# A change to a kernel

A Trainium2 kernel in Tile. Each change is traced through the code before it is run; then its result is given, and at the end why.

## The inputs

From the reference program:

~~~python
kernel_name = 'mk_xattn_ffn_d2_seqx_r4_23f0f0'
~~~

The reference program's inputs, by name, type and shape:

~~~text
x: float32 [2, 1024, 256]
ctx_1024: float32 [2, 64, 256]
L0_xattn_Wq: float32 [256, 512]
L0_xattn_Wk: float32 [256, 512]
L0_xattn_Wv: float32 [256, 512]
L0_xattn_Wo: float32 [512, 256]
L0_xattn_bo: float32 [256]
L0_ffn_W1: float32 [8, 1024, 256]
L0_ffn_b1: float32 [8, 1024]
L0_ffn_W2: float32 [8, 256, 1024]
L0_ffn_b2: float32 [8, 256]
L1_xattn_Wq: float32 [256, 256]
L1_xattn_Wk: float32 [256, 256]
L1_xattn_Wv: float32 [256, 256]
L1_xattn_Wo: float32 [256, 256]
L1_ffn_gamma_x: float32 [256]
L1_ffn_gamma_slot: float32 [256]
L1_ffn_slot_embeds: float32 [8, 128, 256]
L1_ffn_w1: float32 [256, 1024]
L1_ffn_w2: float32 [1024, 256]
~~~

## The kernel

This version passes the check below. Parts that the changes do not touch are left out, as marked.

~~~python
from contextlib import ExitStack
import concourse.bass as bass
import concourse.tile as tile
from concourse import mybir
from concourse.bass import ds, ts
from concourse.masks import make_identity
from concourse._compat import with_exitstack
FP = mybir.dt.float32
AF = mybir.ActivationFunctionType
ALU = mybir.AluOpType
AX = mybir.AxisListType
PSUM = bass.MemoryType.PSUM
P = 128
B = 2
S = 1024
D = 256
DC = D // P
NK = 64
QT = 4
QN = QT * P
NQ = B * S // QN
LN_EPS = 1e-5
RMS_EPS = 1e-12
H0, DH0, WIN, KJ = 8, 64, 4, 16
C0 = H0 * DH0 // P
NBW = B * WIN
NG, FF = 8, 1024
OC = FF // P
GN = B * S // NG
H1, DH1 = 16, 16
C1 = H1 * DH1 // P
NPR = 4
NSLOT = 1024
EC = NSLOT // P
ST = S // P
XW = D + 2
@with_exitstack
def tile_kernel(
    ctx: ExitStack,
    tc: tile.TileContext,
    x: bass.AP,
# ... lines 42 to 55 left out
    slots_in: bass.AP,
    m1: bass.AP,
    m2: bass.AP,
    out: bass.AP,
):
    nc = tc.nc
    const = ctx.enter_context(tc.tile_pool(name="const", bufs=1))
    stat = ctx.enter_context(tc.tile_pool(name="stat", bufs=4))
    psum = ExitStack()
    ps = [
        psum.enter_context(tc.tile_pool(name=f"ps_{i}", bufs=4, space=PSUM)) for i in range(2)
    ]
    def bank(name, side=0):
        return ps[side].tile([P, 512], FP, tag="bank", name=name)
    ident = const.tile([P, P], FP, name="ident")
    make_identity(nc, ident)
    ones = const.tile([P, P], FP, name="ones")
    nc.gpsimd.memset(ones, 1.0)
    p_half = const.tile([P, QT], FP, name="p_half")
    nc.gpsimd.memset(p_half, 0.5)
    m_half = const.tile([P, QT], FP, name="m_half")
    nc.gpsimd.memset(m_half, -0.5)
    xq = [const.tile([P, QT, D], FP, name=f"x{q}") for q in range(NQ)]
    sm_in = const.tile([P, NG * OC + 2 * DC], FP, name="sm_in")
    b1s = sm_in[:, 0 : NG * OC].rearrange("p (g c) -> p g c", g=NG)
    gxs = sm_in[:, NG * OC :].rearrange("p (c k) -> p c k", k=2)
    gx, gs = gxs[:, :, 0], gxs[:, :, 1]
    ggx = const.tile([P, DC], FP, name="ggx")
    parity = const.tile([P, 2], FP, name="parity")
    nc.vector.tensor_reduce(
        parity,
        ident.rearrange("p (hp e d) -> p e hp d", e=2, d=DH1),
        AX.XY,
        ALU.add,
    )
    seT = const.tile([P, DC, NSLOT], FP, name="seT")
    def rows(ap, p=P):
        return ap.rearrange("(c p) n -> p c n", p=p)
    def moments(xt, name):
        st = stat.tile([P, QT, 6], FP, tag="bn", name=f"bn_{name}")
        mv = stat.tile([P, QT, 2], FP, tag="mv", name=f"mv_{name}")
        for t in range(QT):
            nc.vector.bn_stats(st[:, t, :], xt[:, t, :])
            nc.vector.bn_aggr(mv[:, t, :], st[:, t, :])
        rstd = stat.tile([P, QT], FP, tag="rstd", name=f"rstd_{name}")
        nc.gpsimd.tensor_scalar(rstd, mv[:, :, 1], LN_EPS, None, ALU.add)
        nc.gpsimd.tensor_tensor(rstd, rstd, m_half, ALU.pow)
        return mv, rstd
    def transposed(src, dst, name, side=0):
        for c in range(DC):
            pt = bank(f"pt_{name}_{c}", side)
            for t in range(QT):
                nc.tensor.transpose(pt[:, ts(t, P)], src[:, t, ts(c, P)], ident)
            nc.any.tensor_copy(dst[:, c, :], pt)
    with (
        tc.tile_pool(name="w1p", bufs=1, side="right") as w1p,
        tc.tile_pool(name="ln", bufs=2, side="right") as lnp,
    ):
        wq1s = w1p.tile([P, DC, D], FP, name="wq1s")
        wk1s = w1p.tile([P, DC, D], FP, name="wk1s")
        wv1s = w1p.tile([P, DC, D], FP, name="wv1s")
        wo1s = w1p.tile([P, DC, D], FP, name="wo1s")
        se = w1p.tile([P, EC, D], FP, name="se")
        cps = w1p.tile([P, DC * (2 * B + 1) * NK], FP, name="cps")
        ctxd = cps[:, 0 : DC * 2 * B * NK].rearrange("p (c b e s) -> p c b e s", c=DC, b=B, e=2)
        pes = cps[:, DC * 2 * B * NK :].rearrange("p (c s) -> p c s", c=DC)
        def layernorm(xt, name, side=0):
            mv, rstd = moments(xt, name)
            hn = lnp.tile([P, QT, D], FP, tag="hn", name=f"hn_{name}")
            for t in range(QT):
                nc.vector.tensor_scalar(
                    hn[:, t, :], xt[:, t, :], mv[:, t, 0:1], rstd[:, t : t + 1],
                    ALU.subtract, ALU.mult,
                )
            hT = lnp.tile([P, DC, QN], FP, tag="hT", name=f"hT_{name}")
            transposed(hn, hT, name, side)
            return hT
        wide = ExitStack()
        wff = wide.enter_context(tc.tile_pool(name="wff", bufs=3))
        ffc = wide.enter_context(tc.tile_pool(name="ffc", bufs=1))
        weights = {}
        def load_group(g, parts=1):
            w1g = wff.tile([P, OC, D], FP, tag="w1g", name=f"w1g_{g}")
            w2g = wff.tile([P, OC, D], FP, tag="w2g", name=f"w2g_{g}")
            for i in range(parts):
                c = ts(i, OC // parts)
                for t_, w_ in ((w1g, w1), (w2g, w2T)):
                    nc.sync.dma_start(
                        out=t_[:, c, :],
                        in_=w_[g].rearrange("(p c) n -> p c n", c=OC)[:, c, :],
                    )
            weights[g] = (w1g, w2g)
        b2z = ffc.tile([P, NG, D], FP, name="b2z")
        bo_bc = ffc.tile([P, D], FP, name="bo_bc")
        mts, bss = [], []
        def product(g):
# ... lines 152 to 164 left out
            mt = ffc.tile([P, DC, D], FP, name=f"mt_{g}")
# ... lines 166 to 188 left out
        def bias(g):
            pb = bank(f"pbs_{g}", 1)
            nc.tensor.matmul(pb[:, 0:D], lhsT=ones, rhs=b2z[:, g, :], start=True, stop=True)
            bs = ffc.tile([P, D], FP, name=f"bs_{g}")
            nc.any.tensor_copy(bs, pb[:, 0:D])
            bss.append(bs)
        def feed_forward(q):
            hT = layernorm(xq[q], f"f0_{q}")
            for i in range(QN // GN):
                g = q * (QN // GN) + i
                xg = xq[q][:, ts(i, 2), :]
                nc.gpsimd.tensor_tensor(
                    xg, xg, bss[g].unsqueeze(1).to_broadcast([P, 2, D]), ALU.add
                )
                po = bank(f"po_{g}")
                for t in range(2):
                    for dc in range(DC):
                        nc.tensor.matmul(
                            po[:, ts(t, D)],
                            lhsT=hT[:, dc, ds(i * GN + t * P, P)],
                            rhs=mts[g][:, dc, :],
                            start=(dc == 0),
                            stop=(dc == DC - 1),
                        )
                nc.vector.tensor_tensor(
                    xg, xg, po.rearrange("p (t d) -> p t d", t=2), ALU.add
                )
        def load_layer1():
            for t_, s_ in (
                (wk1s, wk1T), (wv1s, wv1T), (wq1s, wq1T), (wo1s, wo1T), (se, slots_in),
            ):
                nc.sync.dma_start(out=t_, in_=rows(s_))
        with tc.tile_pool(name="p0", bufs=1) as p0, tc.tile_pool(name="a0", bufs=2) as a0:
            wk0s = p0.tile([P, DC, H0 * DH0], FP, name="wk0s")
            wv0s = p0.tile([P, DC, H0 * DH0], FP, name="wv0s")
            wq0s = p0.tile([P, C0, D], FP, name="wq0s")
            wo0s = p0.tile([P, C0, D], FP, name="wo0s")
            xr = x.rearrange("(q t p) d -> q p t d", t=QT, p=P)
            nc.scalar.dma_start(out=cps, in_=cp)
            nc.scalar.dma_start(out=sm_in, in_=small)
            nc.scalar.dma_start(out=bo_bc, in_=bo0.partition_broadcast(P))
            nc.gpsimd.memset(b2z, 0.0)
            nc.scalar.dma_start(out=b2z[0:1], in_=b2.unsqueeze(0))
            nc.sync.dma_start(out=wk0s, in_=rows(wk0))
            nc.sync.dma_start(out=wv0s, in_=rows(wv0))
            load_group(0, 4)
            nc.sync.dma_start(out=wq0s, in_=rows(wq0T))
            nc.sync.dma_start(out=xq[0], in_=xr[0])
            load_group(1)
            nc.sync.dma_start(out=wo0s, in_=rows(wo0))
            nc.sync.dma_start(out=xq[1], in_=xr[1])
            load_group(2)
            for q in range(2, NQ):
                nc.sync.dma_start(out=xq[q], in_=xr[q])
            product(0)
            hcT = p0.tile([P, DC, B, NK], FP, name="hcT")
            nc.vector.tensor_tensor(
                hcT,
                ctxd[:, :, :, 0, :],
                pes.unsqueeze(2).to_broadcast([P, DC, B, NK]),
                ALU.add,
            )
            kT = p0.tile([P, C0, P], FP, name="kT")
            vblk = p0.tile([P, C0, NBW, 2, KJ], FP, name="vblk")
            nc.gpsimd.memset(vblk, 0.0)
            nc.gpsimd.tensor_scalar(bo_bc, bo_bc, 1.0 / H0, None, ALU.mult)
            pk = bank("pk0")
            for c in range(C0):
                for dc in range(DC):
                    nc.tensor.matmul(
                        pk[:, ts(c, P)],
                        lhsT=wk0s[:, dc, ts(c, P)],
# ... lines 261 to 282 left out
            wk = p0.tile([P, DC, NBW, H0 * KJ], FP, name="wk")
# ... lines 284 to 300 left out
            vw = p0.tile([P, NBW, D], FP, name="vw")
# ... lines 302 to 318 left out
            def attention0(q):
# ... lines 320 to 330 left out
                NGR = QT * H0
                pscv = psc.rearrange("p (g j) -> p g j", j=KJ)
                mx = stat.tile([P, NGR], FP, tag="mx", name=f"mx_{q}")
                nc.vector.tensor_reduce(mx, pscv, AX.X, ALU.max)
                e_t = a0.tile([P, NGR, KJ], FP, tag="e_t", name=f"e_{q}")
# ... lines 336 to 339 left out
                sm = stat.tile([P, NGR], FP, tag="sm", name=f"sm_{q}")
                nc.vector.tensor_reduce(sm, e_t, AX.X, ALU.add)
                nc.vector.reciprocal(sm, sm)
                at = a0.tile([P, NGR, KJ], FP, tag="at", name=f"at_{q}")
# ... lines 344 to 350 left out
                atT = a0.tile([P, QN], FP, tag="atT", name=f"atT_{q}")
# ... lines 352 to 398 left out
        with (
            tc.tile_pool(name="a1c", bufs=1, side="right") as a1c,
            tc.tile_pool(name="a1", bufs=2, side="right") as a1,
        ):
            def norm_slots():
                sq = a1c.tile([P, D], FP, name="sq")
                sn = a1c.tile([P, EC], FP, name="sn")
                p_half8 = a1c.tile([P, EC], FP, name="p_half8")
                nc.gpsimd.memset(p_half8, 0.5)
                for c in range(EC):
                    nc.scalar.activation(
                        sq, se[:, c, :], AF.Square, accum_out=sn[:, c : c + 1]
                    )
                nc.gpsimd.tensor_tensor(sn, sn, p_half8, ALU.pow)
                nc.vector.tensor_scalar(sn, sn, RMS_EPS, None, ALU.max)
                nc.vector.reciprocal(sn, sn)
                nc.vector.tensor_scalar(sn, sn, float(D) ** 0.5, None, ALU.mult)
                for c in range(EC):
                    nc.vector.tensor_scalar(
                        se[:, c, :], se[:, c, :], sn[:, c : c + 1], None, ALU.mult
                    )
                nc.vector.tensor_tensor(ggx, gx, gs, ALU.mult)
            def turn_slot_rows(dc, h):
                pt = bank(f"pse_{dc}_{h}", 1)
                for c in range(4):
                    nc.tensor.transpose(pt[:, ts(c, P)], se[:, 4 * h + c, ts(dc, P)], ident)
                nc.vector.tensor_scalar(
                    seT[:, dc, ts(h, 512)], pt, ggx[:, dc : dc + 1], None, ALU.mult
                )
            kblk = a1c.tile([P, C1, B, 2, NK], FP, name="kblk")
# ... lines 429 to 447 left out
            vblk1 = a1c.tile([P, B, H1 // 2, 2, DH1], FP, name="vblk1")
# ... lines 449 to 463 left out
            vsum = a1c.tile([P, C1, B], FP, name="vsum")
# ... lines 465 to 482 left out
            def queries(q):
                qTs[q] = a1.tile([P, C1, QN], FP, tag="qT", name=f"qT_{q}")
                for c in range(C1):
                    pq = bank(f"pq_{q}_{c}", 1)
                    for dc in range(DC):
                        nc.tensor.matmul(
                            pq,
                            lhsT=wq1s[:, dc, ts(c, P)],
                            rhs=hTs[q][:, dc, :],
                            start=(dc == 0),
                            stop=(dc == DC - 1),
                        )
                    nc.any.tensor_copy(qTs[q][:, c, :], pq)
            def output(q):
                for i in range(2):
                    pf = bank(f"pf_{q}_{i}", 1)
                    for k in range(2):
                        for c in range(C1):
                            nc.tensor.matmul(
                                pf[:, ts(k, D)],
                                lhsT=oTs[q][:, c, ts(2 * i + k, P)],
                                rhs=wo1s[:, c, :],
                                start=(c == 0),
                                stop=(c == C1 - 1),
                            )
                    xi = xq[q][:, ts(i, 2), :]
                    nc.vector.tensor_tensor(
                        xi, xi, pf.rearrange("p (t d) -> p t d", t=2), ALU.add
                    )
            hTs[0] = layernorm(xq[0], "a1_0", 1)
            queries(0)
            feed_forward(NQ - 1)
            wide.close()
            norm_slots()
            for q in range(NQ):
                b = q * QN // S
                oTs[q] = a1.tile([P, C1, QN], FP, tag="oT", name=f"oT_{q}")
                for c in range(C1):
                    psgs = [bank(f"psg_{q}_{c}_{j}") for j in range(NPR)]
                    for j in range(NPR):
                        r = ds(32 * j, 32)
                        nc.tensor.matmul(
                            psgs[j],
                            lhsT=kblk[r, c, b].rearrange("p e s -> p (e s)"),
                            rhs=qTs[q][r, c, :],
                            start=True,
                            stop=True,
                        )
                    sg = a1.tile([P, NPR, QN], FP, tag="sg", name=f"sg_{q}_{c}")
                    for j in range(NPR):
                        nc.scalar.activation(
                            sg[:, j, :], psgs[j], AF.Tanh, scale=0.5 * DH1**-0.5
                        )
                    if c == 0:
                        if q + 1 < NQ:
                            hTs[q + 1] = layernorm(xq[q + 1], f"a1_{q + 1}", 1)
                        if q > 0:
                            output(q - 1)
                            turn_slot_rows(*divmod(q - 1, 2))
                    elif q + 1 < NQ:
                        queries(q + 1)
                    po = bank(f"poT_{q}_{c}", 1)
                    for j in range(NPR):
                        nc.tensor.matmul(
                            po[ds(32 * j, 32), :],
                            lhsT=vblk1[:, b, NPR * c + j].rearrange("p e d -> p (e d)"),
                            rhs=sg[:, j, :],
                            start=True,
                            stop=True,
                        )
                    nc.vector.tensor_scalar(
                        oTs[q][:, c, :], po, 0.5, vsum[:, c, b : b + 1], ALU.mult, ALU.add
                    )
            turn_slot_rows(1, 1)
            output(NQ - 1)
    psum.close()
    ps = [
        ctx.enter_context(
            tc.tile_pool(name=f"pm_{i}", bufs=n, space=PSUM, reuse_waits="tile")
        )
        for i, n in enumerate((4, 2, 2))
    ]
    outr = out.rearrange("(q t p) d -> q p t d", t=QT, p=P)
    QB = NQ // B
    keep = [
        ctx.enter_context(
            tc.tile_pool(name=f"keep_{b}", bufs=1, side=("left", "right")[b], reuse_waits="tile")
        )
        for b in range(B)
    ]
    slp = ctx.enter_context(
        tc.tile_pool(name="slp", bufs=1, side="right", reuse_waits="tile")
    )
    dsp = ExitStack()
    md = dsp.enter_context(tc.tile_pool(name="md", bufs=1, side="right", reuse_waits="tile"))
    work = ExitStack()
    mw = work.enter_context(tc.tile_pool(name="mw", bufs=2, reuse_waits="tile"))
    ctx.enter_context(tc.manual_schedule(engines={mybir.EngineType.Activation}))
    xhs, xhTs = {}, {}
    lgs = [[None] * ST for _ in range(B)]
    ecTs = [[None] * ST for _ in range(B)]
    ecs, rmaxs, zcs, mTs, mbs = {}, {}, {}, {}, {}
    def copy(engine, dst, src):
        if engine == 0:
            nc.scalar.copy(dst, src)
        else:
            nc.vector.tensor_copy(dst, src)
    def norm_tokens(q):
        mv, rstd = moments(xq[q], f"m_{q}")
        f = stat.tile([P, QT], FP, tag="f", name=f"f_{q}")
        nc.gpsimd.tensor_tensor(f, mv[:, :, 1], p_half, ALU.pow)
        nc.vector.tensor_scalar(f, f, float(D) ** 0.5, None, ALU.mult)
        nc.vector.tensor_tensor(f, f, rstd, ALU.mult)
        nc.vector.tensor_scalar(f, f, RMS_EPS, None, ALU.max)
        nc.vector.reciprocal(f, f)
        nc.vector.tensor_tensor(f, f, rstd, ALU.mult)
        nc.vector.tensor_scalar(f, f, float(D) ** 0.5, None, ALU.mult)
        xh = keep[q // QB].tile([P, QT, XW], FP, name=f"xh_{q}")
        nc.gpsimd.memset(xh[:, :, D:XW], 1.0)
        for t in range(QT):
            nc.vector.tensor_scalar(
                xh[:, t, 0:D], xq[q][:, t, :], mv[:, t, 0:1], f[:, t : t + 1],
                ALU.subtract, ALU.mult,
            )
        xhs[q] = xh
    def turn_tokens(q):
        xhT = mw.tile([P, DC, QN], FP, tag="xhT", name=f"xhT_{q}")
        for c in range(DC):
            pt = bank(f"pt_m_{q}_{c}", 1)
            for t in range(QT):
                nc.tensor.transpose(pt[:, ts(t, P)], xhs[q][:, t, ts(c, P)], ident)
            copy(c, xhT[:, c, :], pt)
        xhTs[q] = xhT
    def logits(b, s):
        q, t = b * QB + s // QT, s % QT
        if s == 0:
            zcs[b] = stat.tile([P, ST], FP, tag="zc", name=f"zc_{b}")
            rmaxs[b] = md.tile([P, NSLOT], FP, tag="rmax", name=f"rmax_{b}")
        lg = keep[b].tile([P, NSLOT], FP, tag=f"lg_{s}", name=f"lg_{b}_{s}")
        lgs[b][s] = lg
        for n in range(NSLOT // 512):
            pl = bank(f"pl_{b}_{s}_{n}", 0)
            for dc in range(DC):
                nc.tensor.matmul(
                    pl,
                    lhsT=xhTs[q][:, dc, ts(t, P)],
                    rhs=seT[:, dc, ts(n, 512)],
                    start=(dc == 0),
                    stop=(dc == DC - 1),
                )
            copy(n, lg[:, ts(n, 512)], pl)
        nm = stat.tile([P, 1], FP, tag="nm", name=f"nm_{b}_{s}")
        nc.vector.tensor_reduce(nm, lg, AX.X, ALU.max, negate=True)
        ec = mw.tile([P, NSLOT], FP, tag="ec", name=f"ec_{b}_{s}", bufs=3)
        nc.scalar.activation(ec, lg, AF.Exp, bias=nm, accum_out=zcs[b][:, s : s + 1])
        ecs[b, s] = ec
        if s > 0:
            nc.vector.tensor_tensor(
                rmaxs[b], lgs[b][0] if s == 1 else rmaxs[b], lg, ALU.max
            )
    def turn(b, s):
        ecT = keep[b].tile([P, EC, P], FP, name=f"ecT_{b}_{s}")
        for c4 in range(EC // 4):
            pe = bank(f"pe_{b}_{s}_{c4}", 1)
            for c in range(4):
                nc.tensor.transpose(pe[:, ts(c, P)], ecs[b, s][:, ts(4 * c4 + c, P)], ident)
            copy(c4, ecT[:, ts(c4, 4), :], pe.rearrange("p (c n) -> p c n", c=4))
        ecTs[b][s] = ecT
    def largest(b):
        mT = stat.tile([P, EC], FP, tag="mT", name=f"mT_{b}")
        for h in range(EC // 4):
            pm = bank(f"pm_{b}_{h}", 2)
            for c in range(4):
                nc.tensor.transpose(pm[:, ts(c, P)], rmaxs[b][:, ts(4 * h + c, P)], ident)
            nc.vector.tensor_reduce(
                mT[:, ts(h, 4)], pm.rearrange("p (c n) -> p c n", c=4), AX.X, ALU.max
            )
        dg = mw.tile([P, EC, P], FP, tag="ec", name=f"dg_{b}", bufs=3)
        nc.vector.tensor_tensor(
            dg,
            ident.unsqueeze(1).to_broadcast([P, EC, P]),
            mT.unsqueeze(2).to_broadcast([P, EC, P]),
            ALU.mult,
        )
        mTs[b] = dg
    def spread(b):
        dgf = mTs[b].rearrange("p c n -> p (c n)")
        mb = md.tile([P, NSLOT], FP, tag="mb", name=f"mb_{b}")
        for n in range(NSLOT // 512):
            pb = bank(f"pb_{b}_{n}", 2)
            nc.tensor.matmul(pb, lhsT=ones, rhs=dgf[:, ts(n, 512)], start=True, stop=True)
            copy(n, mb[:, ts(n, 512)], pb)
        mbs[b] = mb
    def less(b, s):
        nc.gpsimd.tensor_tensor(lgs[b][s], lgs[b][s], mbs[b], ALU.subtract)
    def dispatch(b, s):
        nc.scalar.activation(lgs[b][s], lgs[b][s], AF.Exp)
    slTs, prs, pts, sls, hss = {}, {}, {}, {}, {}
    def gather(b, c):
        pz = bank(f"psl_{b}_{c}", 0)
        for s in range(ST):
            nc.tensor.matmul(
                pz[:, 0:XW],
                lhsT=lgs[b][s][:, ts(c, P)],
                rhs=xhs[b * QB + s // QT][:, s % QT, :],
                start=(s == 0),
                stop=(s == ST - 1),
            )
        rz = stat.tile([P, 1], FP, tag="rz", name=f"rz_{b}_{c}")
        nc.vector.reciprocal(rz, pz[:, D : D + 1])
        sl = m12.tile([P, D], FP, tag="sl", name=f"sl_{b}_{c}", bufs=2)
        nc.vector.tensor_scalar(sl, pz[:, 0:D], rz, None, ALU.mult)
        sls[c] = sl
    def turn_slots(b, c):
        if c % 2 == 0:
            pts[c // 2] = bank(f"pst_{b}_{c // 2}", 1)
        pt = pts[c // 2]
        for dc in range(DC):
            nc.tensor.transpose(
                pt[:, ds(dc * 2 * P + (c % 2) * P, P)], sls[c][:, ts(dc, P)], ident
            )
        if c % 2:
            for dc in range(DC):
                nc.vector.tensor_scalar(
                    slTs[b][:, dc, ds((c // 2) * 2 * P, 2 * P)], pt[:, ts(dc, 2 * P)],
                    gx[:, dc : dc + 1], None, ALU.mult,
                )
    def hidden(b, g, fc):
        ph = bank(f"pmh_{b}_{g}_{fc}", 0)
        for dc in range(DC):
            nc.tensor.matmul(
                ph,
                lhsT=m1s[:, dc, ts(fc, P)],
                rhs=slTs[b][:, dc, ts(g, 512)],
                start=(dc == 0),
                stop=(dc == DC - 1),
            )
        if fc % 2 == 0:
            hss[b, g, fc // 2] = keep[b].tile(
                [P, 2, 512], FP, tag=f"lg_{4 * g + fc // 2}", name=f"mh_{b}_{g}_{fc}"
            )
        nc.scalar.activation(hss[b, g, fc // 2][:, fc % 2, :], ph, AF.Gelu)
    def processed(b, g, c2):
        pp = bank(f"pp_{b}_{g}_{c2}", 2)
        for k in range(2):
            for fc in range(OC):
                nc.tensor.matmul(
                    pp[:, ts(k, D)],
                    lhsT=hss[b, g, fc // 2][:, fc % 2, ts(2 * c2 + k, P)],
                    rhs=m2s[:, fc, :],
                    start=(fc == 0),
                    stop=(fc == OC - 1),
                )
        nc.vector.tensor_copy(
            prs[b][:, ds(4 * g + 2 * c2, 2), :], pp.rearrange("p (k d) -> p k d", k=2)
        )
    def combine(b, s):
        q, t = b * QB + s // QT, s % QT
        pc = bank(f"pc_{b}_{s}", 0)
        for c in range(EC):
            nc.tensor.matmul(
                pc[:, 0:D],
                lhsT=ecTs[b][s][:, c, :],
                rhs=prs[b][:, c, :],
                start=(c == 0),
                stop=(c == EC - 1),
            )
        nc.vector.scalar_tensor_tensor(
            xq[q][:, t, :], pc[:, 0:D], zcs[b][:, s : s + 1], xq[q][:, t, :],
            ALU.mult, ALU.add,
        )
        nc.sync.dma_start(out=outr[q][:, t, :], in_=xq[q][:, t, :])
    LAG = 2
    norm_tokens(0)
    turn_tokens(0)
    for u in range(B * ST + LAG):
        b, s = divmod(u, ST)
        if u >= LAG:
            turn(*divmod(u - LAG, ST))
        if b < B:
            if s % QT == 1:
                q = u // QT + 1
                if q < NQ:
                    norm_tokens(q)
            logits(b, s)
            if s % QT == 2:
                q = u // QT + 1
                if q < NQ:
                    turn_tokens(q)
        v = u - ST
        if v == 1:
            nc.vector.reciprocal(zcs[0], zcs[0])
            largest(0)
        if v == 2:
            spread(0)
        if 2 <= v < 2 + ST:
            less(0, v - 2)
        if 3 <= v < 3 + ST:
            dispatch(0, v - 3)
    dispatch(0, ST - 1)
    nc.vector.reciprocal(zcs[1], zcs[1])
    largest(1)
    spread(1)
    work.close()
    m12 = ctx.enter_context(tc.tile_pool(name="m12", bufs=1, reuse_waits="tile"))
    m1s = m12.tile([P, DC, FF], FP, name="m1s")
    m2s = m12.tile([P, OC, D], FP, name="m2s")
    nc.sync.dma_start(out=m1s, in_=rows(m1))
    nc.sync.dma_start(out=m2s, in_=rows(m2))
    prp = None
    for b in range(B):
        slTs[b] = slp.tile([P, DC, NSLOT], FP, tag="slT", name=f"slT_{b}")
        for c in range(EC):
            gather(b, c)
            if c > 0:
                turn_slots(b, c - 1)
            if b == 0:
                less(1, c)
                if c > 0:
                    dispatch(1, c - 1)
        if b == 0:
            dispatch(1, ST - 1)
            dsp.close()
            prp = ctx.enter_context(
                tc.tile_pool(name="prp", bufs=1, side="right", reuse_waits="tile")
            )
        prs[b] = prp.tile([P, EC, D], FP, tag="pr", name=f"pr_{b}")
        hidden(b, 0, 0)
        turn_slots(b, EC - 1)
        for fc in range(1, OC):
            hidden(b, 0, fc)
        for fc in range(2):
            hidden(b, 1, fc)
        for c2 in range(2):
            processed(b, 0, c2)
        for fc in range(2, OC):
            hidden(b, 1, fc)
        for c2 in range(2):
            processed(b, 1, c2)
        for s in range(ST):
            combine(b, s)
def kernel(**inputs):
    import numpy as _np
    import concourse.bacc as _bacc
    from concourse.bass_utils import run_bass_kernel_spmd as _run
    a = {k: _np.asarray(v) for k, v in inputs.items()}
    pos = _np.arange(NK, dtype=_np.float32)[:, None]
    denom = _np.power(
        _np.float32(10000.0), 2.0 * _np.arange(D // 2, dtype=_np.float32) / _np.float32(D)
# ... lines 832 to 836 left out
    def by_row(t):
        return t.reshape(DC, P, -1).transpose(1, 0, 2).reshape(P, -1)
# ... lines 839 to 863 left out
    for name, v in laid:
        v = _np.ascontiguousarray(v)
        arrays[f"in_{name}_dram"] = v
        args.append(
            nc.dram_tensor(
# ... lines 869 to 871 left out
    args.append(nc.dram_tensor("out_0_dram", (B * S, D), FP, kind="ExternalOutput").ap())
# ... lines 873 to 877 left out
~~~

## The check

Each version is built for the chip and then run in the instruction-level simulator with its race detector on. The run must end, and the outputs must be finite and agree with the reference within bounds. A version can fail by a data race, a semaphore race, a deadlock, NaN or inf, wrong values, a read of memory that it has not written, or a refusal by the build. The simulator fills memory that was never written with NaN and refuses most reads of bytes that still belong to an earlier tile. Tile gives a tile its slot at its first write; tiles of one tag take their slots in the order in which the code first writes them, while other ready work may be reordered; a deadlock over slots is found when the kernel is built.

## Change 1, to the kernel above

~~~diff
--- before.py
+++ after.py
@@ -21,6 +21,7 @@
 NQ = B * S // QN
 LN_EPS = 1e-5
 RMS_EPS = 1e-12
+BIG = 3.4028234e38
 H0, DH0, WIN, KJ = 8, 64, 4, 16
 C0 = H0 * DH0 // P
 NBW = B * WIN
@@ -61,9 +62,8 @@
     nc = tc.nc
     const = ctx.enter_context(tc.tile_pool(name="const", bufs=1))
     stat = ctx.enter_context(tc.tile_pool(name="stat", bufs=4))
-    psum = ExitStack()
     ps = [
-        psum.enter_context(tc.tile_pool(name=f"ps_{i}", bufs=4, space=PSUM)) for i in range(2)
+        ctx.enter_context(tc.tile_pool(name=f"ps_{i}", bufs=4, space=PSUM)) for i in range(2)
     ]
     def bank(name, side=0):
         return ps[side].tile([P, 512], FP, tag="bank", name=name)
@@ -71,6 +71,8 @@
     make_identity(nc, ident)
     ones = const.tile([P, P], FP, name="ones")
     nc.gpsimd.memset(ones, 1.0)
+    zero = const.tile([P, 1], FP, name="zero")
+    nc.gpsimd.memset(zero, 0.0)
     p_half = const.tile([P, QT], FP, name="p_half")
     nc.gpsimd.memset(p_half, 0.5)
     m_half = const.tile([P, QT], FP, name="m_half")
@@ -107,6 +109,199 @@
             for t in range(QT):
                 nc.tensor.transpose(pt[:, ts(t, P)], src[:, t, ts(c, P)], ident)
             nc.any.tensor_copy(dst[:, c, :], pt)
+    outr = out.rearrange("(q t p) d -> q p t d", t=QT, p=P)
+    QB = NQ // B
+    keep, pools = {}, {}
+    def open_pool(name, **kw):
+        pools[name] = ctx.enter_context(
+            tc.tile_pool(name=name, bufs=1, reuse_waits="tile", **kw)
+        )
+        return pools[name]
+    def open_keep(b):
+        keep[b] = open_pool(f"keep_{b}", side=("left", "right")[b])
+    xhs, xhTs = {}, {}
+    lgs = [[None] * ST for _ in range(B)]
+    ecTs = [[None] * ST for _ in range(B)]
+    ecs, rmaxs, zcs, mTs, mbs = {}, {}, {}, {}, {}
+    def copy(engine, dst, src):
+        if engine == 0:
+            nc.scalar.copy(dst, src)
+        else:
+            nc.vector.tensor_copy(dst, src)
+    def norm_tokens(q):
+        mv, rstd = moments(xq[q], f"m_{q}")
+        f = stat.tile([P, QT], FP, tag="f", name=f"f_{q}")
+        nc.gpsimd.tensor_tensor(f, mv[:, :, 1], p_half, ALU.pow)
+        nc.vector.tensor_scalar(f, f, float(D) ** 0.5, None, ALU.mult)
+        nc.vector.tensor_tensor(f, f, rstd, ALU.mult)
+        nc.vector.tensor_scalar(f, f, RMS_EPS, None, ALU.max)
+        nc.vector.reciprocal(f, f)
+        nc.vector.tensor_tensor(f, f, rstd, ALU.mult)
+        nc.vector.tensor_scalar(f, f, float(D) ** 0.5, None, ALU.mult)
+        xh = keep[q // QB].tile([P, QT, XW], FP, name=f"xh_{q}")
+        nc.gpsimd.memset(xh[:, :, D:XW], 1.0)
+        for t in range(QT):
+            nc.vector.tensor_scalar(
+                xh[:, t, 0:D], xq[q][:, t, :], mv[:, t, 0:1], f[:, t : t + 1],
+                ALU.subtract, ALU.mult,
+            )
+        xhs[q] = xh
+    def turn_tokens(q):
+        xhT = pools["mw"].tile([P, DC, QN], FP, tag="xhT", name=f"xhT_{q}", bufs=2)
+        for c in range(DC):
+            pt = bank(f"pt_m_{q}_{c}", 1)
+            for t in range(QT):
+                nc.tensor.transpose(pt[:, ts(t, P)], xhs[q][:, t, ts(c, P)], ident)
+            copy(c, xhT[:, c, :], pt)
+        xhTs[q] = xhT
+    def logits(b, s):
+        q, t = b * QB + s // QT, s % QT
+        if s == 0:
+            zcs[b] = stat.tile([P, ST], FP, tag="zc", name=f"zc_{b}")
+            rmaxs[b] = pools["md"].tile([P, NSLOT], FP, tag="rmax", name=f"rmax_{b}")
+        lg = keep[b].tile([P, NSLOT], FP, tag=f"lg_{s}", name=f"lg_{b}_{s}")
+        lgs[b][s] = lg
+        nm = stat.tile([P, 2], FP, tag="nm", name=f"nm_{b}_{s}")
+        for n in range(NSLOT // 512):
+            pl = bank(f"pl_{b}_{s}_{n}", 0)
+            for dc in range(DC):
+                nc.tensor.matmul(
+                    pl,
+                    lhsT=xhTs[q][:, dc, ts(t, P)],
+                    rhs=seT[:, dc, ts(n, 512)],
+                    start=(dc == 0),
+                    stop=(dc == DC - 1),
+                )
+            nc.vector.tensor_tensor_reduce(
+                lg[:, ts(n, 512)], pl, zero.to_broadcast([P, 512]), -1.0,
+                BIG if n == 0 else nm[:, 0:1], ALU.add, ALU.min, nm[:, n : n + 1],
+            )
+            rm = rmaxs[b][:, ts(n, 512)]
+            if s == 0:
+                nc.scalar.copy(rm, pl)
+            else:
+                nc.vector.tensor_tensor(rm, rm, pl, ALU.max)
+        ec = pools["mw"].tile([P, NSLOT], FP, tag="ec", name=f"ec_{b}_{s}", bufs=3)
+        nc.scalar.activation(
+            ec, lg, AF.Exp, bias=nm[:, 1:2], scale=-1.0, accum_out=zcs[b][:, s : s + 1]
+        )
+        ecs[b, s] = ec
+    def turn(b, s):
+        ecT = keep[b].tile([P, EC, P], FP, name=f"ecT_{b}_{s}")
+        for c4 in range(EC // 4):
+            pe = bank(f"pe_{b}_{s}_{c4}", 1)
+            for c in range(4):
+                nc.tensor.transpose(pe[:, ts(c, P)], ecs[b, s][:, ts(4 * c4 + c, P)], ident)
+            copy(c4, ecT[:, ts(c4, 4), :], pe.rearrange("p (c n) -> p c n", c=4))
+        ecTs[b][s] = ecT
+    def largest(b):
+        mT = stat.tile([P, EC], FP, tag="mT", name=f"mT_{b}")
+        for h in range(EC // 4):
+            pm = bank(f"pm_{b}_{h}", 1)
+            for c in range(4):
+                nc.tensor.transpose(pm[:, ts(c, P)], rmaxs[b][:, ts(4 * h + c, P)], ident)
+            nc.vector.tensor_reduce(
+                mT[:, ts(h, 4)], pm.rearrange("p (c n) -> p c n", c=4), AX.X, ALU.max
+            )
+        dg = pools["mw"].tile([P, EC, P], FP, tag="ec", name=f"dg_{b}", bufs=3)
+        nc.vector.tensor_tensor(
+            dg,
+            ident.unsqueeze(1).to_broadcast([P, EC, P]),
+            mT.unsqueeze(2).to_broadcast([P, EC, P]),
+            ALU.mult,
+        )
+        mTs[b] = dg
+    def spread(b):
+        dgf = mTs[b].rearrange("p c n -> p (c n)")
+        mb = pools["md"].tile([P, NSLOT], FP, tag="mb", name=f"mb_{b}")
+        for n in range(NSLOT // 512):
+            pb = bank(f"pb_{b}_{n}", 1)
+            nc.tensor.matmul(pb, lhsT=ones, rhs=dgf[:, ts(n, 512)], start=True, stop=True)
+            copy(n, mb[:, ts(n, 512)], pb)
+        mbs[b] = mb
+    def less(b, s):
+        nc.gpsimd.tensor_tensor(lgs[b][s], lgs[b][s], mbs[b], ALU.add)
+    def dispatch(b, s):
+        nc.scalar.activation(lgs[b][s], lgs[b][s], AF.Exp, scale=-1.0)
+    slTs, prs, pts, sls, hss, m12s = {}, {}, {}, {}, {}, []
+    def gather(b, c):
+        pz = bank(f"psl_{b}_{c}", 0)
+        for s in range(ST):
+            nc.tensor.matmul(
+                pz[:, 0:XW],
+                lhsT=lgs[b][s][:, ts(c, P)],
+                rhs=xhs[b * QB + s // QT][:, s % QT, :],
+                start=(s == 0),
+                stop=(s == ST - 1),
+            )
+        rz = stat.tile([P, 1], FP, tag="rz", name=f"rz_{b}_{c}")
+        nc.vector.reciprocal(rz, pz[:, D : D + 1])
+        sl = pools["m12"].tile([P, D], FP, tag="sl", name=f"sl_{b}_{c}", bufs=2)
+        nc.vector.tensor_scalar(sl, pz[:, 0:D], rz, None, ALU.mult)
+        sls[c] = sl
+    def turn_slots(b, c):
+        if c % 2 == 0:
+            pts[c // 2] = bank(f"pst_{b}_{c // 2}", 1)
+        pt = pts[c // 2]
+        for dc in range(DC):
+            nc.tensor.transpose(
+                pt[:, ds(dc * 2 * P + (c % 2) * P, P)], sls[c][:, ts(dc, P)], ident
+            )
+        if c % 2:
+            for dc in range(DC):
+                nc.vector.tensor_scalar(
+                    slTs[b][:, dc, ds((c // 2) * 2 * P, 2 * P)], pt[:, ts(dc, 2 * P)],
+                    gx[:, dc : dc + 1], None, ALU.mult,
+                )
+    def hidden(b, g, fc):
+        ph = bank(f"pmh_{b}_{g}_{fc}", 0)
+        for dc in range(DC):
+            nc.tensor.matmul(
+                ph,
+                lhsT=m12s[0][:, dc, ts(fc, P)],
+                rhs=slTs[b][:, dc, ts(g, 512)],
+                start=(dc == 0),
+                stop=(dc == DC - 1),
+            )
+        if fc % 2 == 0:
+            hss[b, g, fc // 2] = keep[b].tile(
+                [P, 2, 512], FP, tag=f"lg_{4 * g + fc // 2}", name=f"mh_{b}_{g}_{fc}"
+            )
+        nc.scalar.activation(hss[b, g, fc // 2][:, fc % 2, :], ph, AF.Gelu)
+    def processed(b, g, c2):
+        pp = bank(f"pp_{b}_{g}_{c2}", 1)
+        for k in range(2):
+            for fc in range(OC):
+                nc.tensor.matmul(
+                    pp[:, ts(k, D)],
+                    lhsT=hss[b, g, fc // 2][:, fc % 2, ts(2 * c2 + k, P)],
+                    rhs=m12s[1][:, fc, :],
+                    start=(fc == 0),
+                    stop=(fc == OC - 1),
+                )
+        if c2 == 0:
+            prs[b, g] = pools["md"].tile(
+                [P, EC // 2, D], FP, tag=("rmax", "mb")[g], name=f"pr_{b}_{g}"
+            )
+        nc.vector.tensor_copy(
+            prs[b, g][:, ts(c2, 2), :], pp.rearrange("p (k d) -> p k d", k=2)
+        )
+    def combine(b, s):
+        q, t = b * QB + s // QT, s % QT
+        pc = bank(f"pc_{b}_{s}", 0)
+        for c in range(EC):
+            nc.tensor.matmul(
+                pc[:, 0:D],
+                lhsT=ecTs[b][s][:, c, :],
+                rhs=prs[b, c // 4][:, c % 4, :],
+                start=(c == 0),
+                stop=(c == EC - 1),
+            )
+        nc.vector.scalar_tensor_tensor(
+            xq[q][:, t, :], pc[:, 0:D], zcs[b][:, s : s + 1], xq[q][:, t, :],
+            ALU.mult, ALU.add,
+        )
+        nc.sync.dma_start(out=outr[q][:, t, :], in_=xq[q][:, t, :])
     with (
         tc.tile_pool(name="w1p", bufs=1, side="right") as w1p,
         tc.tile_pool(name="ln", bufs=2, side="right") as lnp,
@@ -229,11 +424,11 @@
             nc.scalar.dma_start(out=bo_bc, in_=bo0.partition_broadcast(P))
             nc.gpsimd.memset(b2z, 0.0)
             nc.scalar.dma_start(out=b2z[0:1], in_=b2.unsqueeze(0))
+            load_group(0, 4)
             nc.sync.dma_start(out=wk0s, in_=rows(wk0))
+            nc.sync.dma_start(out=xq[0], in_=xr[0])
             nc.sync.dma_start(out=wv0s, in_=rows(wv0))
-            load_group(0, 4)
             nc.sync.dma_start(out=wq0s, in_=rows(wq0T))
-            nc.sync.dma_start(out=xq[0], in_=xr[0])
             load_group(1)
             nc.sync.dma_start(out=wo0s, in_=rows(wo0))
             nc.sync.dma_start(out=xq[1], in_=xr[1])
@@ -513,6 +708,10 @@
             queries(0)
             feed_forward(NQ - 1)
             wide.close()
+            open_keep(0)
+            open_pool("md")
+            work = ExitStack()
+            pools["mw"] = work.enter_context(tc.tile_pool(name="mw", bufs=1, reuse_waits="tile"))
             norm_slots()
             for q in range(NQ):
                 b = q * QN // S
@@ -541,6 +740,11 @@
                             turn_slot_rows(*divmod(q - 1, 2))
                     elif q + 1 < NQ:
                         queries(q + 1)
+                        if q + 2 == NQ:
+                            norm_tokens(0)
+                    else:
+                        turn_tokens(0)
+                        logits(0, 0)
                     po = bank(f"poT_{q}_{c}", 1)
                     for j in range(NPR):
                         nc.tensor.matmul(
@@ -555,207 +759,11 @@
                     )
             turn_slot_rows(1, 1)
             output(NQ - 1)
-    psum.close()
-    ps = [
-        ctx.enter_context(
-            tc.tile_pool(name=f"pm_{i}", bufs=n, space=PSUM, reuse_waits="tile")
-        )
-        for i, n in enumerate((4, 2, 2))
-    ]
-    outr = out.rearrange("(q t p) d -> q p t d", t=QT, p=P)
-    QB = NQ // B
-    keep = [
-        ctx.enter_context(
-            tc.tile_pool(name=f"keep_{b}", bufs=1, side=("left", "right")[b], reuse_waits="tile")
-        )
-        for b in range(B)
-    ]
-    slp = ctx.enter_context(
-        tc.tile_pool(name="slp", bufs=1, side="right", reuse_waits="tile")
-    )
-    dsp = ExitStack()
-    md = dsp.enter_context(tc.tile_pool(name="md", bufs=1, side="right", reuse_waits="tile"))
-    work = ExitStack()
-    mw = work.enter_context(tc.tile_pool(name="mw", bufs=2, reuse_waits="tile"))
     ctx.enter_context(tc.manual_schedule(engines={mybir.EngineType.Activation}))
-    xhs, xhTs = {}, {}
-    lgs = [[None] * ST for _ in range(B)]
-    ecTs = [[None] * ST for _ in range(B)]
-    ecs, rmaxs, zcs, mTs, mbs = {}, {}, {}, {}, {}
-    def copy(engine, dst, src):
-        if engine == 0:
-            nc.scalar.copy(dst, src)
-        else:
-            nc.vector.tensor_copy(dst, src)
-    def norm_tokens(q):
-        mv, rstd = moments(xq[q], f"m_{q}")
-        f = stat.tile([P, QT], FP, tag="f", name=f"f_{q}")
-        nc.gpsimd.tensor_tensor(f, mv[:, :, 1], p_half, ALU.pow)
-        nc.vector.tensor_scalar(f, f, float(D) ** 0.5, None, ALU.mult)
-        nc.vector.tensor_tensor(f, f, rstd, ALU.mult)
-        nc.vector.tensor_scalar(f, f, RMS_EPS, None, ALU.max)
-        nc.vector.reciprocal(f, f)
-        nc.vector.tensor_tensor(f, f, rstd, ALU.mult)
-        nc.vector.tensor_scalar(f, f, float(D) ** 0.5, None, ALU.mult)
-        xh = keep[q // QB].tile([P, QT, XW], FP, name=f"xh_{q}")
-        nc.gpsimd.memset(xh[:, :, D:XW], 1.0)
-        for t in range(QT):
-            nc.vector.tensor_scalar(
-                xh[:, t, 0:D], xq[q][:, t, :], mv[:, t, 0:1], f[:, t : t + 1],
-                ALU.subtract, ALU.mult,
-            )
-        xhs[q] = xh
-    def turn_tokens(q):
-        xhT = mw.tile([P, DC, QN], FP, tag="xhT", name=f"xhT_{q}")
-        for c in range(DC):
-            pt = bank(f"pt_m_{q}_{c}", 1)
-            for t in range(QT):
-                nc.tensor.transpose(pt[:, ts(t, P)], xhs[q][:, t, ts(c, P)], ident)
-            copy(c, xhT[:, c, :], pt)
-        xhTs[q] = xhT
-    def logits(b, s):
-        q, t = b * QB + s // QT, s % QT
-        if s == 0:
-            zcs[b] = stat.tile([P, ST], FP, tag="zc", name=f"zc_{b}")
-            rmaxs[b] = md.tile([P, NSLOT], FP, tag="rmax", name=f"rmax_{b}")
-        lg = keep[b].tile([P, NSLOT], FP, tag=f"lg_{s}", name=f"lg_{b}_{s}")
-        lgs[b][s] = lg
-        for n in range(NSLOT // 512):
-            pl = bank(f"pl_{b}_{s}_{n}", 0)
-            for dc in range(DC):
-                nc.tensor.matmul(
-                    pl,
-                    lhsT=xhTs[q][:, dc, ts(t, P)],
-                    rhs=seT[:, dc, ts(n, 512)],
-                    start=(dc == 0),
-                    stop=(dc == DC - 1),
-                )
-            copy(n, lg[:, ts(n, 512)], pl)
-        nm = stat.tile([P, 1], FP, tag="nm", name=f"nm_{b}_{s}")
-        nc.vector.tensor_reduce(nm, lg, AX.X, ALU.max, negate=True)
-        ec = mw.tile([P, NSLOT], FP, tag="ec", name=f"ec_{b}_{s}", bufs=3)
-        nc.scalar.activation(ec, lg, AF.Exp, bias=nm, accum_out=zcs[b][:, s : s + 1])
-        ecs[b, s] = ec
-        if s > 0:
-            nc.vector.tensor_tensor(
-                rmaxs[b], lgs[b][0] if s == 1 else rmaxs[b], lg, ALU.max
-            )
-    def turn(b, s):
-        ecT = keep[b].tile([P, EC, P], FP, name=f"ecT_{b}_{s}")
-        for c4 in range(EC // 4):
-            pe = bank(f"pe_{b}_{s}_{c4}", 1)
-            for c in range(4):
-                nc.tensor.transpose(pe[:, ts(c, P)], ecs[b, s][:, ts(4 * c4 + c, P)], ident)
-            copy(c4, ecT[:, ts(c4, 4), :], pe.rearrange("p (c n) -> p c n", c=4))
-        ecTs[b][s] = ecT
-    def largest(b):
-        mT = stat.tile([P, EC], FP, tag="mT", name=f"mT_{b}")
-        for h in range(EC // 4):
-            pm = bank(f"pm_{b}_{h}", 2)
-            for c in range(4):
-                nc.tensor.transpose(pm[:, ts(c, P)], rmaxs[b][:, ts(4 * h + c, P)], ident)
-            nc.vector.tensor_reduce(
-                mT[:, ts(h, 4)], pm.rearrange("p (c n) -> p c n", c=4), AX.X, ALU.max
-            )
-        dg = mw.tile([P, EC, P], FP, tag="ec", name=f"dg_{b}", bufs=3)
-        nc.vector.tensor_tensor(
-            dg,
-            ident.unsqueeze(1).to_broadcast([P, EC, P]),
-            mT.unsqueeze(2).to_broadcast([P, EC, P]),
-            ALU.mult,
-        )
-        mTs[b] = dg
-    def spread(b):
-        dgf = mTs[b].rearrange("p c n -> p (c n)")
-        mb = md.tile([P, NSLOT], FP, tag="mb", name=f"mb_{b}")
-        for n in range(NSLOT // 512):
-            pb = bank(f"pb_{b}_{n}", 2)
-            nc.tensor.matmul(pb, lhsT=ones, rhs=dgf[:, ts(n, 512)], start=True, stop=True)
-            copy(n, mb[:, ts(n, 512)], pb)
-        mbs[b] = mb
-    def less(b, s):
-        nc.gpsimd.tensor_tensor(lgs[b][s], lgs[b][s], mbs[b], ALU.subtract)
-    def dispatch(b, s):
-        nc.scalar.activation(lgs[b][s], lgs[b][s], AF.Exp)
-    slTs, prs, pts, sls, hss = {}, {}, {}, {}, {}
-    def gather(b, c):
-        pz = bank(f"psl_{b}_{c}", 0)
-        for s in range(ST):
-            nc.tensor.matmul(
-                pz[:, 0:XW],
-                lhsT=lgs[b][s][:, ts(c, P)],
-                rhs=xhs[b * QB + s // QT][:, s % QT, :],
-                start=(s == 0),
-                stop=(s == ST - 1),
-            )
-        rz = stat.tile([P, 1], FP, tag="rz", name=f"rz_{b}_{c}")
-        nc.vector.reciprocal(rz, pz[:, D : D + 1])
-        sl = m12.tile([P, D], FP, tag="sl", name=f"sl_{b}_{c}", bufs=2)
-        nc.vector.tensor_scalar(sl, pz[:, 0:D], rz, None, ALU.mult)
-        sls[c] = sl
-    def turn_slots(b, c):
-        if c % 2 == 0:
-            pts[c // 2] = bank(f"pst_{b}_{c // 2}", 1)
-        pt = pts[c // 2]
-        for dc in range(DC):
-            nc.tensor.transpose(
-                pt[:, ds(dc * 2 * P + (c % 2) * P, P)], sls[c][:, ts(dc, P)], ident
-            )
-        if c % 2:
-            for dc in range(DC):
-                nc.vector.tensor_scalar(
-                    slTs[b][:, dc, ds((c // 2) * 2 * P, 2 * P)], pt[:, ts(dc, 2 * P)],
-                    gx[:, dc : dc + 1], None, ALU.mult,
-                )
-    def hidden(b, g, fc):
-        ph = bank(f"pmh_{b}_{g}_{fc}", 0)
-        for dc in range(DC):
-            nc.tensor.matmul(
-                ph,
-                lhsT=m1s[:, dc, ts(fc, P)],
-                rhs=slTs[b][:, dc, ts(g, 512)],
-                start=(dc == 0),
-                stop=(dc == DC - 1),
-            )
-        if fc % 2 == 0:
-            hss[b, g, fc // 2] = keep[b].tile(
-                [P, 2, 512], FP, tag=f"lg_{4 * g + fc // 2}", name=f"mh_{b}_{g}_{fc}"
-            )
-        nc.scalar.activation(hss[b, g, fc // 2][:, fc % 2, :], ph, AF.Gelu)
-    def processed(b, g, c2):
-        pp = bank(f"pp_{b}_{g}_{c2}", 2)
-        for k in range(2):
-            for fc in range(OC):
-                nc.tensor.matmul(
-                    pp[:, ts(k, D)],
-                    lhsT=hss[b, g, fc // 2][:, fc % 2, ts(2 * c2 + k, P)],
-                    rhs=m2s[:, fc, :],
-                    start=(fc == 0),
-                    stop=(fc == OC - 1),
-                )
-        nc.vector.tensor_copy(
-            prs[b][:, ds(4 * g + 2 * c2, 2), :], pp.rearrange("p (k d) -> p k d", k=2)
-        )
-    def combine(b, s):
-        q, t = b * QB + s // QT, s % QT
-        pc = bank(f"pc_{b}_{s}", 0)
-        for c in range(EC):
-            nc.tensor.matmul(
-                pc[:, 0:D],
-                lhsT=ecTs[b][s][:, c, :],
-                rhs=prs[b][:, c, :],
-                start=(c == 0),
-                stop=(c == EC - 1),
-            )
-        nc.vector.scalar_tensor_tensor(
-            xq[q][:, t, :], pc[:, 0:D], zcs[b][:, s : s + 1], xq[q][:, t, :],
-            ALU.mult, ALU.add,
-        )
-        nc.sync.dma_start(out=outr[q][:, t, :], in_=xq[q][:, t, :])
+    open_keep(1)
+    open_pool("slp", side="right")
     LAG = 2
-    norm_tokens(0)
-    turn_tokens(0)
-    for u in range(B * ST + LAG):
+    for u in range(1, B * ST + LAG):
         b, s = divmod(u, ST)
         if u >= LAG:
             turn(*divmod(u - LAG, ST))
@@ -784,14 +792,15 @@
     largest(1)
     spread(1)
     work.close()
-    m12 = ctx.enter_context(tc.tile_pool(name="m12", bufs=1, reuse_waits="tile"))
-    m1s = m12.tile([P, DC, FF], FP, name="m1s")
-    m2s = m12.tile([P, OC, D], FP, name="m2s")
-    nc.sync.dma_start(out=m1s, in_=rows(m1))
-    nc.sync.dma_start(out=m2s, in_=rows(m2))
-    prp = None
+    m12 = open_pool("m12")
+    m12s += [
+        m12.tile([P, DC, FF], FP, name="m1s"),
+        m12.tile([P, OC, D], FP, name="m2s"),
+    ]
+    for t_, s_ in zip(m12s, (m1, m2)):
+        nc.sync.dma_start(out=t_, in_=rows(s_))
     for b in range(B):
-        slTs[b] = slp.tile([P, DC, NSLOT], FP, tag="slT", name=f"slT_{b}")
+        slTs[b] = pools["slp"].tile([P, DC, NSLOT], FP, tag="slT", name=f"slT_{b}")
         for c in range(EC):
             gather(b, c)
             if c > 0:
@@ -802,11 +811,6 @@
                     dispatch(1, c - 1)
         if b == 0:
             dispatch(1, ST - 1)
-            dsp.close()
-            prp = ctx.enter_context(
-                tc.tile_pool(name="prp", bufs=1, side="right", reuse_waits="tile")
-            )
-        prs[b] = prp.tile([P, EC, D], FP, tag="pr", name=f"pr_{b}")
         hidden(b, 0, 0)
         turn_slots(b, EC - 1)
         for fc in range(1, OC):
~~~

### Trace

1. Inventory of the diff, in order.
 - `BIG` is added, used as the seed of a min.
 - The two PSUM pools `ps_0`, `ps_1` (4 banks each) move from `psum` to `ctx`.
 - `zero` [P,1] is added to `const` and memset.
 - The last-phase helpers move above the layer pools and use `pools[...]` and `keep[b]`. `bank(..., 2)` becomes `bank(..., 1)`.
 - `logits` now stores negated logits with `tensor_tensor_reduce`, with `nm` [P,2]; `rmaxs` is fed from PSUM.
 - `less` adds instead of subtracting; `dispatch` uses `scale=-1.0`.
 - `prs` becomes two [P,4,256] tiles in tags `rmax` and `mb` of `md`.
 - The sync DMAs of layer 0 change order.
 - `keep_0`, `md`, `mw` open on the left after `wide.close()`.
 - `norm_tokens(0)`, `turn_tokens(0)`, `logits(0, 0)` move into the attention loop.
 - The old block goes; the `u` loop starts at 1; `m12s` replaces `m1s`, `m2s`.

2. PSUM. Before, 4+4 banks were closed and 4+2+2 opened. Now 4+4 stay, 8 in all, the full count per partition. Does any call still use side 2? `largest`, `spread` and `processed` all pass 1, so the two-element list is enough.

3. `zero` is written by `nc.gpsimd.memset(zero, 0.0)` before every reader and is broadcast as an SBUF operand beside `pl`. The Trainium skill's PSUM page allows a VectorE instruction one tensor input from PSUM; here `pl` is that one and `zero` is SBUF. `rm` with `pl` is likewise one each.

4. Sign algebra. `lg` = -(pl + 0). The min over the first half starts at `BIG`, the second at `nm[:, 0:1]`, so `nm[:, 1]` = -max. `Exp(-1.0 * lg + nm[:, 1])` = exp(pl - max). `less` gives mb - pl, and `dispatch` with `scale=-1.0` gives exp(pl - mb). The signs agree.

5. `rmaxs` at s=0 is `nc.scalar.copy(rm, pl)` for both halves; s=1 to 7 take the max in place. The old special case `lgs[b][0] if s == 1` is replaced consistently, since `lg` is now negated.

6. SBUF in bytes per partition, last phase, with 32-byte padding.
 - `const`: 512 + 512 + 3×32 + 16384 + 288 + 2×32 + 8192 = 26048.
 - `stat`, printed tags at 4 slots: 384 + 128 + 128 + 512 + 512 + 5×128 = 2304.
 - each `keep`: 2×4128 + 8×4096 + 8×4096 = 73792.
 - `md` 8192, `mw` 8192 + 12288 = 20480, `slp` 8192.
 - Total: 26048 + 2304 + 147584 + 8192 + 20480 + 8192 = 212800.
 The usable space is about 208 KiB, leaving almost nothing. The earlier version had the same sum without `zero`, 32 bytes less. The total fits as far as the printed tags go.

7. SBUF during the attention loop. Left: 26048 + 2304 + 73792 + 8192 + 20480 = 130816. Right: `w1p` 18944, `ln` 16384, `a1` 32768, and the printed part of `a1c` 1024 + 3×32 + 2048 + 2048 = 5216, giving 73312. Sum 204128, with about 8,700 to spare. Parts of `a1c` are left out, so this is not exact, but nothing printed exceeds the limit.

8. `prs` slots. `pr_0_0` takes the `rmax` slot after `largest(1)` has read `rmaxs[1]`; `pr_0_1` takes the `mb` slot after the last `less(1, 7)`. Both last reads are earlier in program order. For b=1 the new tiles wait for the `combine(0, s)` reads, whose inputs are already produced. No cycle appears. `m12` needs 8192 + 8192 + 2048 = 18432, below the 20480 freed by `work.close()`.

9. DMA reordering: each tile is still loaded once and Tile orders its readers. No byte changes writer.

10. `norm_tokens(0)` sits under `elif q + 1 < NQ` with `q + 2 == NQ`, so q=2, c=1. It reads `xq[0]`. Is that final? `output(q - 1)` ran with q=1, which is `output(0)`; the last update of `xq[0]` precedes it. `keep[0]` is open. Closed.

11. `turn_tokens(0)` and `logits(0, 0)` are in the `else`: c=1 and q=3. `pools["mw"]` and `pools["md"]` exist. Their `pl` banks on side 0 reuse the four `psgs` banks after the `AF.Tanh` reads that precede them. No slot deadlock.

12. What does `logits(0, 0)` read? `rhs=seT[:, dc, ts(n, 512)]` for n=0,1 and dc=0,1: all four quarters of `seT`. Who has written them by then? The only writer is `turn_slot_rows(dc, h)`, writing `seT[:, dc, ts(h, 512)]`. In the loop it is called at c=0 for q>0 as `divmod(q - 1, 2)`:
 - q=1: (0,0).
 - q=2: (0,1).
 - q=3: (1,0).
 The fourth, `turn_slot_rows(1, 1)`, stands after the loop, next to `output(NQ - 1)`, and the diff leaves it there.

13. So at q=3, c=1 the matmul with n=1, dc=1 reads `seT[:, 1, 512:1024]`, 2048 bytes per partition that nothing has written. Can the scheduler rescue this by running the later write first? Dependencies follow program order: the read comes first, so the later write is ordered after it as a write-after-read. The matmul cannot receive those values on any schedule.

14. Could those bytes hold something valid by accident? `seT` is in `const` with `bufs=1`, opened first and never released, under its own name; no earlier tile holds that space. The bytes are never-written memory, which the simulator fills with NaN. In the earlier version all logits came after `turn_slot_rows(1, 1)`, so the move of `logits(0, 0)` removed that order.

15. Consequence downstream: `pl` for n=1 would be NaN in every column, reaching `lg`, `ec`, `rmaxs[0]` and so all of batch 0. The cause and first event is the read itself.

16. Remaining places, briefly. The loop from u=1 still does `norm_tokens(1)` at u=1, `turn_tokens(1)` at u=2 and `turn(0, 0)` at u=2, all after their inputs. `keep_1` opens before `norm_tokens(2)` at u=5. The hidden lines of `attention0` and `product` are not needed for this verdict.

17. Weighing: the tight space sum is unchanged but for 32 bytes, and slots and signs close. The read of the unwritten quarter of `seT` is certain on every schedule. The forecast is a failure by reading memory that was never written; the NaN that follows is its effect and could be the form in which it is reported.

Verdict before the run: it reads memory that it has not written, or goes out of bounds (chance of passing: 3 in 100).

### Result

The version read memory that it had not written, or went out of bounds.

~~~text
RuntimeError: Attempt to read data for sbuf tensor seT_88 (id: 18) accessed memory that's uninitialized
~~~

## Trying a fix

Steps 12 and 13 found it: the message's `seT_88` (id 18) is the `seT` tile, whose quarter `seT[:, 1, 512:1024]` is unwritten when `logits(0, 0)` reads it. `turn_slot_rows(1, 1)` must precede that call; the `else` branch supplies this and keeps the early logits.

~~~diff
--- before.py
+++ after.py
@@ -744,4 +744,5 @@
                             norm_tokens(0)
                     else:
+                        turn_slot_rows(1, 1)
                         turn_tokens(0)
                         logits(0, 0)
@@ -758,5 +759,4 @@
                         oTs[q][:, c, :], po, 0.5, vsum[:, c, b : b + 1], ALU.mult, ALU.add
                     )
-            turn_slot_rows(1, 1)
             output(NQ - 1)
     ctx.enter_context(tc.manual_schedule(engines={mybir.EngineType.Activation}))
~~~

All four quarters of `seT` are then written before the first logits, each once, from `se` and `ggx` that `norm_slots()` finished. The moved call takes one side 1 bank, read by its own `tensor_scalar`, so no slot cycle appears and no space is added. The remaining risk is a second fault, hidden by the early stop, in the negated logits or the reused `rmax` and `mb` slots; their algebra and order look sound. Chance of passing: 88 in 100.

The patched version passed the check.

The pass confirms that the four quarters of `seT` are written before `logits(0, 0)`, and that the early stop hid no second fault that the check finds; it shows nothing of a chip, on which the patched version was not run. The patch cures the fault and gives up no part of the change: one call moves earlier. Beside `turn_slot_rows(*divmod(q - 1, 2))` at c=0 of q=3 would also serve. The run tested both hunks together.

## Why change 1 failed

Tile takes dependencies from program order, so a write that stands after a read cannot feed it. In the original kernel all logits stood after the attention loop and its last slot transposes, and that order protected them.

The code settles harm on a chip (not run): the matmul would multiply whatever bytes SBUF held there, giving wrong logits.

The trace in hindsight. Steps 12 and 13 decided it, and they hold. The recount agrees: 212800 bytes in step 6, leaving almost nothing of about 208 KiB, and 204128 in step 7, leaving about 8,700. Those two sums cover printed tiles only, as both steps say. The pass of the patched version settles the doubts over space and slots, as the build accepts it and the run ends, and those over the signs in steps 4 and 5, as its values agree within the bounds. Step 15's spread of NaN was not seen, since the read was refused first.

To carry over. When a consumer moves earlier into a loop that fills its input piece by piece, list the pieces written up to that trip and check that every slice it reads is among them, including any piece written after the loop.
